# A change to a kernel

A Trainium2 kernel in raw Bass. Each change is traced through the code before it is run; then its result is given, and at the end why.

## The inputs

From the reference program:

~~~python
kernel_name = 'mk_prb_d1_jaxref_r4_5bc7a8'
_drawn_inputs = setup_inputs
def setup_inputs(seed: int=0):
    np.random.seed(seed)
    _w = jnp.asarray
    def _L0_attn_setup():
        import jax, jax.numpy as jnp
        import numpy as np
        D_MODEL = 256
        N_HEADS = 16
        D_HEAD = D_MODEL // N_HEADS
        WIN = 64
        NEG_INF = -1e+30
        def _band_mask(nb: int):
            ti = jnp.arange(WIN)[:, None]
            tj = jnp.arange(2 * WIN)[None, :]
            base = (tj >= ti + 1) & (tj <= ti + WIN)
            first = base & (tj >= WIN)
            rest = jnp.broadcast_to(base, (nb - 1, WIN, 2 * WIN))
            return jnp.concatenate([first[None], rest], axis=0)
        key = jax.random.key(seed)
        k1, k2, k3 = jax.random.split(key, 3)
        B, L = (4, 1024)
        x = jax.random.normal(k1, (B, L, D_MODEL), dtype=jnp.float32)
        w_qkv = jax.random.normal(k2, (D_MODEL, 3 * D_MODEL), dtype=jnp.float32) * (1.0 / np.sqrt(D_MODEL))
        w_out = jax.random.normal(k3, (D_MODEL, D_MODEL), dtype=jnp.float32) * (1.0 / np.sqrt(D_MODEL))
        return {'x': x, 'w_qkv': w_qkv, 'w_out': w_out}
    _L0_attn_in = _L0_attn_setup()
    def _L0_ffn_setup():
        import jax, jax.numpy as jnp
        import numpy as np
        E = 8
        K = 2
        CAP_FACTOR = 1.0
        key = jax.random.key(seed)
        k0, k1, k2, k3 = jax.random.split(key, 4)
        B, S, M, H = (4, 512, 256, 1024)
        x = jax.random.normal(k0, (B, S, M), jnp.float32)
        wg = jax.random.normal(k1, (M, E), jnp.float32) * 0.02
        w1 = jax.random.normal(k2, (E, M, H), jnp.float32) * 0.02
        b1 = jnp.zeros((E, H), jnp.float32)
        w2 = jax.random.normal(k3, (E, H, M), jnp.float32) * 0.02
        b2 = jnp.zeros((E, M), jnp.float32)
        return {'x': x, 'wg': wg, 'w1': w1, 'b1': b1, 'w2': w2, 'b2': b2}
    _L0_ffn_in = _L0_ffn_setup()
    _d = {'L0_attn_x': _L0_attn_in['x'], 'L0_attn_w_qkv': _L0_attn_in['w_qkv'], 'L0_attn_w_out': _L0_attn_in['w_out'], 'L0_ffn_wg': _L0_ffn_in['wg'], 'L0_ffn_w1': _L0_ffn_in['w1'], 'L0_ffn_b1': _L0_ffn_in['b1'], 'L0_ffn_w2': _L0_ffn_in['w2'], 'L0_ffn_b2': _L0_ffn_in['b2']}
    _x0 = _d['L0_attn_x']
    _d['L0_attn_x'] = jax.random.normal(jax.random.fold_in(jax.random.key(seed), 1), (4, 1024, 256), dtype=_x0.dtype)
    del _x0
    return _d
def setup_inputs(seed=0):
    import zlib
    import numpy as np
    out = dict(_drawn_inputs(seed))
    spreads = {'L0_ffn_b1': (0.0, 0.1), 'L0_ffn_b2': (0.0, 0.1)}
    factors = {}
    for name, (base, spread) in spreads.items():
        noise = np.random.default_rng([zlib.crc32(name.encode()), seed]).standard_normal(out[name].shape)
        drawn = base * np.exp(spread * noise) if base else spread * noise
        out[name] = jnp.asarray(drawn.astype(out[name].dtype))
    for name, factor in factors.items():
        out[name] = (out[name] * factor).astype(out[name].dtype)
    return out
~~~

## The kernel

This version passes the check below. Parts that the changes do not touch are left out, as marked.

~~~python
import concourse.bass as bass
from concourse import mybir
from contextlib import ExitStack
fp32 = mybir.dt.float32
fp32r = mybir.dt.float32r
bf16 = mybir.dt.bfloat16
u32 = mybir.dt.uint32
i32 = mybir.dt.int32
ALU = mybir.AluOpType
ACT = mybir.ActivationFunctionType
AX = mybir.AxisListType
P = 128
B, L, D = 4, 1024, 256
N = B * L
KD = D // P
NT = N // P
E, K, H = 8, 2, 1024
CAP = K * N // E
HC = H // P
ST = CAP // P
HALF = CAP // 2
NH, DH, WIN = 16, 16, 64
# ... lines 23 to 28 left out
def alone(eng, sem, value):
    eng.wait_ge(sem, value)
    eng.sem_inc(Mem.passed, 1)
def split_products(pe, out, pairs, n_start=True, n_stop=True):
    last, n = None, 3 * len(pairs)
# ... lines 34 to 39 left out
def norm_phase(nc, m, x, xn_dram, wg, b1, w_qkv, w_out, w1):
    G, C = 4, 4
    TURNS = NT // (G * C)
    ctx = ExitStack()
    with ctx:
        sb = lambda n, s, d: ctx.enter_context(nc.sbuf_tensor(n, s, d))
        sem = lambda n: ctx.enter_context(nc.semaphore(n))
        ps = lambda n: ctx.enter_context(nc.psum_tensor(n, [P, 512], fp32))
        each = lambda n: [sem(f"{n}{c}") for c in range(C)]
        xin = [sb(f"n_xin{c}", [P, TURNS * G, D], fp32) for c in range(C)]
        xnb = [sb(f"n_xn{c}", [P, TURNS * G, D], fp32) for c in range(C)]
        stats = sb("n_stats", [P, TURNS * C, G, 6], fp32)
        total, gap, spread, gap2, mean, var, std, rstd, shift = (
            sb(f"n_{n}", [P, TURNS * C, G], fp32)
            for n in ("total", "gap", "spread", "gap2", "mean", "var", "std", "rstd", "shift"))
        warm = sb("n_warm", [P, 512], bf16)
        warm_out = sb("n_warm_out", [P, 1], fp32)
        WARM = 20
        PAIRS = TURNS * C // 2
        ROOTS_AT = (1, 3, 4)
        ON_DVE = [((0,), (0, 1))] * (PAIRS - 1) + [((0, 1, 2), (0, 1, 2))]
# ... lines 61 to 67 stand in the diff
        psT = [ps(f"n_psT{i}") for i in range(4)]
        psL, psX, psB = ps("n_psL"), ps("n_psX"), ps("n_psB")
        x_in = [sem(f"n_x_in{i}") for i in range(TURNS * C)]
        norm_done, xn_out = each("n_norm_done"), sem("n_xn_out")
        wg_in, w_in, weights_in, warm_set = sem("n_wg_in"), sem("n_w_in"), sem("n_weights_in"), sem("n_warm_set")
# ... lines 73 to 79 stand in the diff
        xv = x.rearrange("b (t p) d -> p (b t) d", p=P)
        xnv = xn_dram.rearrange("(t p) d -> p t d", p=P)
        block = ctx.enter_context(nc.Block())
        TD = KD * C
        def normalise(eng, n, tiles):
            i, c = n // C, n % C
            for j in tiles:
                eng.tensor_scalar(xnb[c][:, i * G + j, :], xin[c][:, i * G + j, :], mean[:, n, j:j + 1], rstd[:, n, j:j + 1],
                                  ALU.subtract, ALU.mult).then_inc(norm_done[c], 1)
        @block.sync
        def _(sp):
            for i in range(TURNS):
                for c in range(C):
                    t = (i * C + c) * G
                    sp.dma_start(xin[c][:, i * G:(i + 1) * G, :], xv[:, t:t + G, :]).then_inc(x_in[i * C + c], 16)
            sp.dma_start(m.raw_qkv[:, :, :], w_qkv.rearrange("(k p) n -> p k n", p=P)).then_inc(weights_in, 16)
            sp.dma_start(m.raw_out[:, :, :], w_out.rearrange("(k p) n -> p k n", p=P)).then_inc(weights_in, 16)
            sp.dma_start(m.raw1[:, :, :], w1[0].rearrange("(k p) h -> p k h", p=P)).then_inc(weights_in, 16)
            for i in range(TURNS):
                for c in range(C):
                    sp.wait_ge(norm_done[c], G * (i + 1))
                    t = (i * C + c) * G
                    sp.dma_start(xnv[:, t:t + G, :], xnb[c][:, i * G:(i + 1) * G, :]).then_inc(xn_out, 16)
            sp.wait_ge(weights_in, 48)
            sp.wait_ge(xn_out, 16 * TURNS * C)
        @block.gpsimd
        def _(pool):
            pool.memset(m.eye[:, :], 0.0).then_inc(made, 1)
            pool.wait_ge(made, 1)
            pool.affine_select(out=m.eye[:, :], in_=m.eye[:, :], compare_op=ALU.not_equal, fill=1.0,
                               base=0, pattern=[[-1, P]], channel_multiplier=1).then_inc(consts, 1)
            pool.memset(m.mask[:, :, :], 0.0).then_inc(made, 1)
            n = 2
            for sign in (1, -1):
                pool.wait_ge(made, n)
                for first in range(2):
                    for s in range(2):
                        part = m.mask[s * WIN:(s + 1) * WIN, first, :]
                        pool.affine_select(out=part, in_=part, compare_op=ALU.is_ge, fill=NEG,
                                           base=-1 if sign == 1 else WIN, pattern=[[sign, 2 * WIN]],
                                           channel_multiplier=-sign).then_inc(made, 1)
                        n += 1
            pool.wait_ge(made, n)
            pool.memset(m.mask[:, 1, 0:WIN], NEG)
            for q in range(PAIRS):
# ... lines 125 to 144 stand in the diff
                ins.then_inc(chain, 1)
                dve.wait_ge(chain, value)
            def statistics(n):
                dve.wait_ge(x_in[n], 16)
                for j in range(G):
                    ins = dve.bn_stats(stats[:, n, j, :], xin[n % C][:, n // C * G + j, :])
                return ins
            def variances(q, ins):
                pair = slice(2 * q, 2 * q + 2)
                link(ins, 3 * q + 1)
                even = lambda k: stats[:, pair, :, k]
                dve.tensor_tensor(total[:, pair, :], even(1), even(4), ALU.add)
                dve.tensor_tensor(gap[:, pair, :], even(1), even(4), ALU.subtract)
                link(dve.tensor_tensor(spread[:, pair, :], even(2), even(5), ALU.add), 3 * q + 2)
                dve.tensor_scalar(mean[:, pair, :], total[:, pair, :], 0.5, None, ALU.mult)
                link(dve.scalar_tensor_tensor(gap2[:, pair, :], gap[:, pair, :], 0.25, gap[:, pair, :], ALU.mult, ALU.mult),
                     3 * q + 3)
                dve.scalar_tensor_tensor(var[:, pair, :], spread[:, pair, :], 1.0 / D, gap2[:, pair, :], ALU.mult, ALU.add)\
                    .then_inc(var_done, 1)
            def finish(q):
# ... lines 165 to 168 left out
                dve.scalar_tensor_tensor(shift[:, pair, :], mean[:, pair, :], -1.0, rstd[:, pair, :], ALU.mult, ALU.mult)\
# ... lines 170 to 174 left out
            dve.memset(psL[:, :], 0.0).then_inc(consts, 1)
            for q in range(PAIRS):
                statistics(2 * q)
                if q:
                    finish(q - 1)
                variances(q, statistics(2 * q + 1))
            finish(PAIRS - 1)
            dve.wait_ge(consts, 3)
# ... lines 183 to 190 stand in the diff
            dve.tensor_copy(m.b1T[:, :], psB[:, 0:E * HC])
        @block.scalar
        def _(act):
            act.dma_start(wgs[:, :, :], wg.rearrange("(k p) e -> p k e", p=P)).then_inc(wg_in, 16)
            act.dma_start(raw_b1[:, :], b1.rearrange("e (c p) -> (e c) p", p=P)).then_inc(w_in, 16)
            act.sem_inc(xT_done, 4)
            act.sem_inc(lT_copied, 1)
            act.sem_inc(l_copied, 1)
# ... lines 199 to 204 left out
            def scaled(q):
                act.wait_ge(rstd_done, q + 1)
                for h in range(2):
                    n = 2 * q + h
                    i, c = n // C, n % C
                    for j in ON_ACT[q][h]:
                        act.activation(xnb[c][:, i * G + j, :], xin[c][:, i * G + j, :], ACT.Identity,
                                       scale=rstd[:, n, j:j + 1], bias=shift[:, n, j:j + 1]).then_inc(norm_done[c], 1)
            def logits_out(i):
                act.wait_ge(lT_done, i + 2)
                act.activation(lT[:, :], psL[:, :], ACT.Copy).then_inc(lT_copied, 1)
            def logits_in(i):
                act.wait_ge(l_done, i + 1)
                act.activation(m.logits[:, i * C * G:(i + 1) * C * G, :].rearrange("p (c j) e -> p j c e", c=C),
                               psX[:, :].rearrange("p (j c r) -> p j c r", j=G, c=C)[:, :, :, 0:E],
                               ACT.Copy).then_inc(l_copied, 1)
            roots(0)
            for n in range(TURNS * C):
                i, c = n // C, n % C
                if n % 2 == 0:
                    scaled(n // 2)
                if c == 0 and i:
# ... lines 227 to 237 stand in the diff
            logits_in(TURNS - 1)
        @block.tensor
        def _(pe):
            pe.wait_ge(warm_set, 1)
            for _ in range(WARM):
                pe.matmul(psB[:, :], warm[:, 0:P], warm[:, :], start=True, stop=True)
            pe.sem_inc(t_done, TD)
            pe.sem_inc(lT_done, 1)
            pe.wait_ge(consts, 3)
            pe.wait_ge(wg_in, 16)
            for i in range(TURNS):
                for c in range(C):
                    pe.wait_ge(norm_done[c], G * (i + 1))
                    pe.wait_ge(xT_done, i * TD + KD * (c + 1))
                    for k in range(KD):
                        for j in range(G):
                            last = pe.transpose(psT[c % 2 * 2 + k][:, j * P:(j + 1) * P],
                                                xnb[c][:, i * G + j, k * P:(k + 1) * P], m.eye[:, :])
                        last.then_inc(t_done, 1)
                pe.wait_ge(xT_done, 4 + (i + 1) * TD)
# ... lines 258 to 264 stand in the diff
                pe.wait_ge(l_copied, i + 1)
                for j in range(G):
                    last = pe.transpose(psX[:, j * P:(j + 1) * P], lT[:, j * P:(j + 1) * P], m.eye[:, :])
                last.then_inc(l_done, 1)
            pe.wait_ge(w_in, 16)
            pe.transpose(psB[:, 0:E * HC], raw_b1[:, :], m.eye[0:E * HC, 0:E * HC]).then_inc(b1_t, 1)
def route_phase(nc, m, xn_dram, w2, b2):
    C = K * NT
    ctx = ExitStack()
    with ctx:
        sb = lambda n, s, d: ctx.enter_context(nc.sbuf_tensor(n, s, d))
        sem = lambda n: ctx.enter_context(nc.semaphore(n))
        ps = lambda n: ctx.enter_context(nc.psum_tensor(n, [P, 512], fp32))
        t8 = lambda n: sb(n, [P, NT, E], fp32)
        tc = lambda n, d=fp32: sb(n, [P, C], d)
        shifted, ex, rest, tmp, tmp2 = t8("r_sh"), t8("r_ex"), t8("r_rest"), t8("r_t"), t8("r_t2")
        warm = sb("r_warm", [P, 1], fp32)
        top, second, den = (sb(f"r_{n}", [P, NT], fp32) for n in ("top", "second", "den"))
        eid8 = sb("r_eid8", [P, K, NT], fp32)
        topv = sb("r_topv", [P, K, NT], fp32)
        OHb = sb("r_OHb", [P, C, E], bf16)
        cum = sb("r_cum", [P, C, E], fp32)
        pos8 = sb("r_pos8", [P, C, E], fp32)
        keep = tc("r_keep")
        pos, valid, kept, over, base = tc("r_pos"), tc("r_valid"), tc("r_kept"), tc("r_over"), tc("r_base")
        dint, abint, abf = tc("r_di", i32), sb("r_abi", [P, 2, C], i32), sb("r_abf", [P, 2, C], bf16)
        tri = sb("r_tri", [P, P], bf16)
        ones = sb("r_onesb", [P, P], bf16)
        zeros = sb("r_zeros", [P, P], bf16)
# ... lines 294 to 303 stand in the diff
        xTh, xTl = m.xTh0, m.xTl0
        psA = [ps(f"r_psA{i}") for i in range(2)]
        item_done, item_free = sem("r_item_done"), sem("r_item_free")
        consts = sem("r_consts")
        chain = sem("r_chain")
        sh_done = sem("r_sh_done")
        ex_done = sem("r_ex_done")
        oh_done = sem("r_oh_done")
# ... lines 312 to 318 stand in the diff
        assert C // R == UT
        wide = lambda t, g, n: t[:, g * R:(g + 1) * R].unsqueeze(1).broadcast_to([P, n, R])
        @block.sync
        def _(sp):
            sp.dma_start(m.raw2[:, :, :], w2[0].rearrange("(c p) d -> p c d", p=P)).then_inc(late_in, 16)
# ... lines 324 to 330 left out
        def _(pool):
            it = dict(allow_small_or_imprecise_dtypes=True)
            pool.iota(iota_e8[:, :], pattern=[[1, E]], base=-E, channel_multiplier=0, **it).then_inc(consts, 1)
            pool.iota(iota_p[:, :], pattern=[[1, 1]], base=0, channel_multiplier=1, **it).then_inc(consts, 1)
            pool.memset(zeros[:, :], 0.0).then_inc(consts, 1)
            pool.memset(ones[:, :], 1.0).then_inc(consts, 1)
            pool.wait_ge(consts, 4)
# ... lines 338 to 360 stand in the diff
                    for s in range(2):
                        ins = act.activation(m.q0[:, n // 2, :, s, :],
                                             psA[n % 2][:, :].rearrange("p (n t) -> p n t", t=WIN),
                                             ACT.Copy, scale=m.parity[:, s:s + 1])
                else:
                    ins = act.activation(m.k0[:, n // 2, WIN:WIN + UL], psA[n % 2][:, :], ACT.Copy)
                ins.then_inc(item_free, 1)
            for g in range(C // R):
# ... lines 369 to 377 stand in the diff
        @block.tensor
        def _(pe):
            pe.wait_ge(consts, CONSTS)
            pe.wait_ge(oh_done, 1)
            flat = OHb[:, :, :].rearrange("p c e -> p (c e)")
            pe.matmul(pre_ps[:, :], tri[:, :], flat, start=True, stop=True)
            pe.matmul(tot_ps[:, :], ones[:, :], flat, start=True, stop=True).then_inc(sums_done, 1)
            for n in range(4):
# ... lines 386 to 388 left out
                split_products(pe, psA[n % 2][:, :],
                               [(m.wqkv_h[:, k, w], m.wqkv_l[:, k, w], xTh[:, k, :], xTl[:, k, :])
                                for k in range(KD)]).then_inc(item_done, 1)
            pe.matmul(tab_ps[:, 0:2 * E * ST], zeros[:, :], zeros[:, :], start=True, stop=False)
            for g in range(C // R):
                pe.wait_ge(item_free, 4 + g - 1)
                tile, vc = slice(g * P, (g + 1) * P), slice(2 * D, 3 * D)
                split_products(pe, psA[g % 2][:, 0:D],
                               [(xTh[:, k, tile], xTl[:, k, tile], m.wqkv_h[:, k, vc], m.wqkv_l[:, k, vc])
                                for k in range(KD)]).then_inc(item_done, 1)
                for part in (hot_b, hot_tile, hot_place):
# ... lines 400 to 406 stand in the diff
        def _(dve):
            count = [0]
            def link(ins):
                count[0] += 1
                ins.then_inc(chain, 1)
                dve.wait_ge(chain, count[0])
            tokb = lambda t: t.unsqueeze(2).broadcast_to([P, NT, E])
            expb = lambda t: t.unsqueeze(1).broadcast_to([P, NT, E])
            ids = expb(iota_e8[:, :])
            hot = lambda k: OHb[:, k * NT:(k + 1) * NT, :]
            link(dve.tensor_reduce(top[:, :], m.logits[:, :, :], AX.X, ALU.max))
            ins = dve.tensor_tensor(shifted[:, :, :], m.logits[:, :, :], tokb(top[:, :]), ALU.subtract)
            ins.then_inc(sh_done, 1)
            dve.wait_ge(sh_done, 1)
            dve.wait_ge(consts, 1)
            link(dve.scalar_tensor_tensor(tmp[:, :, :], shifted[:, :, :], 0.0, ids, ALU.is_equal, ALU.mult))
# ... lines 423 to 425 left out
            link(dve.scalar_tensor_tensor(rest[:, :, :], hot(0), -4.0, ex[:, :, :], ALU.mult, ALU.add))
            link(dve.tensor_reduce(second[:, :], rest[:, :, :], AX.X, ALU.max))
            link(dve.tensor_tensor(tmp[:, :, :], rest[:, :, :], tokb(second[:, :]), ALU.is_equal))
            link(dve.tensor_tensor(tmp2[:, :, :], tmp[:, :, :], ids, ALU.mult))
            link(dve.tensor_reduce(eid8[:, 1, :], tmp2[:, :, :], AX.X, ALU.min))
            dve.tensor_tensor(hot(1), ids, tokb(eid8[:, 1, :]), ALU.is_equal).then_inc(oh_done, 1)
            link(dve.tensor_scalar(den[:, :], second[:, :], 1.0, None, ALU.add))
            link(dve.reciprocal(topv[:, 0, :], den[:, :]))
            link(dve.tensor_tensor(topv[:, 1, :], second[:, :], topv[:, 0, :], ALU.mult))
# ... lines 435 to 438 left out
            for e in range(E):
                ins = dve.tensor_tensor_scan(cum[:, :, e], keep[:, :], tot[:, :, e], 0.0, ALU.mult, ALU.add)
            link(ins)
            link(dve.tensor_tensor(flat(pos8[:, :, :]), flat(cum[:, :, :]), pre_ps[:, :], ALU.add))
            link(dve.tensor_tensor(cum[:, :, :], pos8[:, :, :], OHb[:, :, :], ALU.mult))
            link(dve.tensor_reduce(pos[:, :], cum[:, :, :], AX.X, ALU.add))
            dve.tensor_scalar(over[:, :], pos[:, :], float(CAP), 2.0 * E * CAP, ALU.is_ge, ALU.mult)
            link(dve.scalar_tensor_tensor(base[:, :], eid8[:, :, :].rearrange("p k t -> p (k t)"), float(CAP), pos[:, :],
                                          ALU.mult, ALU.add))
            link(dve.scalar_tensor_tensor(dint[:, :], base[:, :], float(E * CAP), over[:, :], ALU.add, ALU.add))
            dve.tensor_single_scalar(abint[:, 0, :], dint[:, :], 7, ALU.arith_shift_right)
            link(dve.tensor_single_scalar(abint[:, 1, :], dint[:, :], P - 1, ALU.bitwise_and))
            link(dve.tensor_copy(abf[:, :, :], abint[:, :, :]))
            for g in range(C // R):
                if g >= 2:
# ... lines 454 to 459 stand in the diff
            link(dve.tensor_tensor(kept[:, :], pos[:, :], valid[:, :], ALU.mult))
# ... lines 461 to 466 stand in the diff
                                          ALU.mult, ALU.add))
def moe_phase(nc, m, xn_dram, w1, w2, y_dram):
    YR, FR = len(m.y_out), 4
    ctx = ExitStack()
    with ctx:
        sb = lambda n, s, d: ctx.enter_context(nc.sbuf_tensor(n, s, d))
        sem = lambda n: ctx.enter_context(nc.semaphore(n))
        ps = lambda n: ctx.enter_context(nc.psum_tensor(n, [P, 512], fp32))
        raw1, raw2, w1h, w1l = m.raw1, m.raw2, m.w1h, m.w1l
        w2h, w2l = sb("m_w2h", [P, HC, D], fp32r), sb("m_w2l", [P, HC, D], fp32r)
        idx = sb("m_idx", [P, ST], u32)
        xg = [sb(f"m_xg{j}", [P, D], fp32) for j in range(ST)]
# ... lines 479 to 484 left out
        psT = [ps(f"m_psT{i}") for i in range(2)]
        raw1_in, raw2_in, xnr_in = sem("m_raw1_in"), sem("m_raw2_in"), sem("m_xnr_in")
        w1h_done, w1l_done, w2h_done, w2l_done = (sem(f"m_{n}") for n in ("w1h_d", "w1l_d", "w2h_d", "w2l_d"))
        idx_done = sem("m_idx_done")
        xg_in = [sem(f"m_xg_in{j}") for j in range(ST)]
        t_done = sem("m_t_done")
# ... lines 491 to 509 left out
        def _(sp):
# ... lines 511 to 513 left out
            sp.sem_inc(raw1_in, 16)
            sp.sem_inc(raw2_in, 16)
            def body(e, last):
                if not last:
                    alone(sp, w1h_done, e + 1)
                    alone(sp, w1l_done, e + 1)
                    sp.dma_start(raw1[:, :, :], w1v[:, bass.ds((e + 1) * KD, KD), :]).then_inc(raw1_in, 16)
                    alone(sp, w2h_done, (e + 1) * HC)
                    alone(sp, w2l_done, (e + 1) * HC)
                    sp.dma_start(raw2[:, :, :], w2v[:, bass.ds((e + 1) * HC, HC), :]).then_inc(raw2_in, 16)
                for s in range(ST):
                    alone(sp, yb_done, e * ST + s + 3)
                    sp.dma_start(yv[:, bass.ds(e * ST + s, 1), :], yb[:, s % YR:s % YR + 1, :]).then_inc(y_out[s % YR], 16)
            experts(sp, body)
            sp.wait_ge(xnr_in, 16)
# ... lines 529 to 541 stand in the diff
                    alone(pool, y_done, (e + 1) * ST)
                alone(pool, raw2_in, (e + 1) * 16)
                for c in range(HC):
                    if c > 2:
                        alone(pool, hl_done, e * U + FR + 2 * c - 4)
                    pool.tensor_copy(w2h[:, c, :], raw2[:, c, :]).then_inc(w2h_done, 1)
                    alone(pool, w2h_done, e * HC + c + 1)
                    pool.tensor_tensor(w2l[:, c, :], raw2[:, c, :], w2h[:, c, :].bitcast(fp32), ALU.subtract)\
# ... lines 550 to 556 left out
        def _(act):
            def w1_high(e):
                act.wait_ge(raw1_in, (e + 1) * 16)
                act.activation(w1h[:, :, :], raw1[:, :, :], ACT.Copy).then_inc(w1h_done, 1)
            def x_high(e, groups):
                for g in groups:
                    act.wait_ge(t_done, e * TG + g + 1)
                    act.activation(xh[:, g % KD, (g // KD) * HALF:(g // KD + 1) * HALF], psT[g % 2][:, :], ACT.Copy)\
                        .then_inc(xh_done, 1)
            act.sem_inc(w1h_done, 1)
            x_high(0, range(KD))
            def body(e, last):
                for u in range(U):
                    act.wait_ge(f_done, e * U + u + 1)
                    alone(act, hl_done, e * U + u + 1)
                    bias = m.b1T[:, bass.ds(e * HC + u % HC, 1)]
                    act.activation(hf[:, u % FR, :], psF[u % 4][:, :], ACT.Relu, bias=bias)
                    if u == 0:
                        alone(act, y_done, (e + 1) * ST)
# ... lines 576 to 584 left out
        def _(dve):
            def w1_low(e):
                dve.wait_ge(w1h_done, e + 1)
                dve.tensor_tensor(w1l[:, :, :], raw1[:, :, :], w1h[:, :, :].bitcast(fp32), ALU.subtract)\
                    .then_inc(w1l_done, 1)
            def x_low(e, groups):
                for g in groups:
                    k, half = g % KD, g // KD
                    dve.wait_ge(xh_done, e * TG + g + 1)
                    dve.tensor_tensor(xl[:, k, half * HALF:(half + 1) * HALF], psT[g % 2][:, :],
                                      xh[:, k, half * HALF:(half + 1) * HALF].bitcast(fp32), ALU.subtract)\
                        .then_inc(xl_done, 1)
            def y_row(e, s):
                dve.wait_ge(y_done, (e + 1) * ST + s + 1)
                dve.wait_ge(y_out[s % YR], 16 * (ST // YR * e + s // YR + 1))
                dve.tensor_tensor(yb[:, s % YR:s % YR + 1, :], psY[s % 2][:, 0:D].unsqueeze(1),
                                  m.b2b[:, bass.ds(e, 1), :], ALU.add).then_inc(yb_done, 1)
            dve.sem_inc(hl_done, FR)
# ... lines 603 to 609 stand in the diff
                    dve.wait_ge(hh_done, e * U + u + 1)
                    dve.tensor_tensor(hl[:, u // HC, u % HC, :], hf[:, u % FR, :],
                                      hh[:, u // HC, u % HC, :].bitcast(fp32), ALU.subtract).then_inc(hl_done, 1)
                    if u in LATE:
                        x_low(e, (LATE[u],))
                for s in range(ST):
                    y_row(e, s)
                    if s == 1 and not last:
                        w1_low(e + 1)
# ... lines 619 to 622 left out
        def _(pe):
            def transposes(e, groups):
                for g in groups:
                    k, half = g % KD, g // KD
                    pe.wait_ge(xl_done, e * TG + g + 1)
                    for j in range(ST // 2):
                        if k == 0:
                            pe.wait_ge(xg_in[half * ST // 2 + j], (e + 1) * 16)
                        last = pe.transpose(psT[g % 2][:, j * P:(j + 1) * P],
                                            xg[half * ST // 2 + j][:, k * P:(k + 1) * P], m.eye[:, :])
# ... lines 633 to 639 stand in the diff
                for u in range(U):
                    half, c = u // HC, u % HC
                    if c == 0:
                        pe.wait_ge(xl_done, e * TG + 2 + KD * (half + 1))
                    pe.wait_ge(hl_done, e * U + u + 1)
                    cols = slice(half * HALF, (half + 1) * HALF)
                    split_products(pe, psF[u % 4][:, :],
                                   [(w1h[:, k, c * P:(c + 1) * P], w1l[:, k, c * P:(c + 1) * P],
# ... lines 648 to 652 left out
                for s in range(ST):
                    half, j = s // (ST // 2), s % (ST // 2)
                    if j == 0:
                        pe.wait_ge(hl_done, e * U + FR + HC * (half + 1))
                    pe.wait_ge(yb_done, e * ST + s + 1)
# ... lines 658 to 663 left out
def attention_phase(nc, m, x, xn_dram, y_dram, out):
    UT = L // 2 // P
    UL = UT * P
    UB = UL // WIN
# ... lines 668 to 683 left out
    for i, (kind, _) in enumerate(ITEMS):
# ... lines 685 to 690 left out
    PR, PTR, YG = 8, 8, 4
    GRP = 4
    ctx = ExitStack()
    with ctx:
        sb = lambda n, s, d: ctx.enter_context(nc.sbuf_tensor(n, s, d))
        sem = lambda n: ctx.enter_context(nc.semaphore(n))
        ps = lambda n: ctx.enter_context(nc.psum_tensor(n, [P, 512], fp32))
# ... lines 698 to 714 left out
        idx = [sb(f"a_idx{u}", [P, K, UT], u32) for u in range(2)]
# ... lines 716 to 728 left out
        t_done, pT_done = two("a_t_done"), two("a_pT_done")
        pv_done = sem("a_pv_done")
        o_even, o_free, o_high, o_low = (sem(f"a_o_{n}") for n in ("even", "free", "high", "low"))
        res_in, res_out = two("a_res_in"), two("a_res_out")
        idx_done = sem("a_idx_done")
# ... lines 734 to 771 left out
        def _(sp):
            sp.sem_inc(xn_in, 32)
            sp.sem_inc(shift_in, 16)
# ... lines 775 to 780 left out
            def store(b, u, i, first, last):
                for j in (i - 1, i):
                    alone(sp, item_free[j % 2], count(b, u, j, first, last) + 1)
                sp.dma_start(ov[:, bass.ds(b * 2 * UT + (u - 1) * UT, UT), :], res[1 - u][:, :, :])\
                    .then_inc(res_out[1 - u], 16)
            def body(b, first, last):
                for u in range(2):
                    end = last and u == 1
                    if not end:
                        if not (first and u == 0):
                            alone(sp, s_done, (b * 2 + u) * STEPS)
                        sp.dma_start(kT[1 - u][:, :, 0:WIN], kT[u][:, :, UL:UL + WIN]).then_inc(halo_in, 16)
                    if not last:
                        alone(sp, item_done[1], count(b, u, 1, first, last) + 1)
                        sp.dma_start(xnr[:, :, :], xnv[:, bass.ds(b * 2 * UT + (u + 2) * UT, UT), :])\
                            .then_inc(xn_in, 16)
                    if not (first and u == 0):
                        store(b, u, O_FIRST + UT - 1, first, last)
                        if not end:
                            alone(sp, res_out[1 - u], 16 * (b + u))
                            sp.dma_start(res[1 - u][:, :, :], xv[:, bass.ds(b * 2 * UT + (u + 1) * UT, UT), :])\
                                .then_inc(res_in[1 - u], 16)
                    if not end:
                        for i in (NI - 2, NI - 1):
                            alone(sp, item_free[i % 2], count(b, u, i, first, last) + 1)
# ... lines 806 to 814 left out
        def _(pool):
            slots = m.slots[:, :].rearrange("p (k t) -> p k t", k=K)
            pool.tensor_copy(idx[0][:, :, :], slots[:, :, 0:UT]).then_inc(idx_done, 1)
            for r in range(len(m.y_out)):
                pool.wait_ge(m.y_out[r], 16 * (E * ST // len(m.y_out) + 1))
            def body(b, first, last):
                for t in range(BS):
                    u, s, r = t // STEPS, t % STEPS, t % PR
                    alone(pool, rsum_done, b * BS + t + 1)
                    for j in range(BLK):
                        e = pr[:, r, j, :]
                        pool.tensor_scalar(e, e, rsum[:, r, j:j + 1], 0.0, ALU.mult, ALU.add).then_inc(norm_done, 1)
                    if s == 0:
                        alone(pool, idx_done, b * 2 + u + 1)
                    if s % 2 == 0:
                        i = s // 2
                        if not (first and u == 0 and i < YG):
                            alone(pool, acc, (b * 2 + u) * K * UT + i - YG + 1)
                        pool.indirect_dma_start(yg[i % YG][:, :], None, y_dram,
                                                bass.IndirectOffsetOnAxis(ap=idx[u][:, i % K, i // K:i // K + 1],
                                                                          axis=0)).then_inc(yg_in[i % YG], 16)
                    if s == STEPS // 2 and not (last and u == 1):
                        pool.tensor_copy(idx[1 - u][:, :, :],
                                         slots[:, :, bass.ds(b * 2 * UT + (u + 1) * UT, UT)]).then_inc(idx_done, 1)
            batches(pool, body, lambda b: None)
        @block.scalar
        def _(act):
            def read_item(kind, j, u, n, bank):
# ... lines 843 to 845 left out
                if kind == "x":
                    act.activation(xTh[:, j, :], psA[bank][:, :], ACT.Copy).then_inc(x_high, 1)
                elif kind == "q":
                    for s in range(2):
                        ins = act.activation(qz[u][:, j, :, s, :], psA[bank][:, :].rearrange("p (n t) -> p n t", n=UB),
                                             ACT.Copy, scale=parity[:, s:s + 1])
                    ins.then_inc(item_free[bank], 1)
                else:
                    act.activation(va[u][:, j, :], psA[bank][:, 0:D], ACT.Copy).then_inc(item_free[bank], 1)
            for i in range(2):
                act.sem_inc(item_free[i], PRO // 2)
            act.sem_inc(x_high, KD)
            def steps(b, ts, first, last):
                for t in ts:
                    g = lagged(t, LAG_O, first)
                    if g is not None and g < BS and g % GRP == GRP - 1:
# ... lines 862 to 865 left out
                        act.activation(of[:, r, :, :], group_out()[:, :, 0, :], ACT.Copy, scale=parity[:, 0:1])\
                            .then_inc(o_even, 1)
                    g = lagged(t, LAG_O + 1, first)
                    if g is not None and g % GRP == GRP - 1:
                        act.wait_ge(o_free, b * (BS // GRP) + g // GRP + 1)
                        act.activation(o_cols(oTh, g), of[:, g // GRP % 2, :, :], ACT.Copy).then_inc(o_high, 1)
# ... lines 872 to 877 left out
                    if t < BS:
                        r = t % PR
                        for j in range(BLK):
                            act.wait_ge(max_done, (b * BS + t) * BLK + j + 1)
                            e = pr[:, r, j, :]
                            act.activation(e, e, ACT.Exp, scale=-1.0, bias=nmax[:, r, j:j + 1],
# ... lines 884 to 887 left out
        def _(dve):
            def read_item(kind, j, u, n, bank, xh_count):
                if kind == "x":
                    dve.wait_ge(x_high, xh_count)
                    dve.tensor_tensor(xTl[:, j, :], psA[bank][:, :], xTh[:, j, :].bitcast(fp32), ALU.subtract)\
# ... lines 893 to 896 left out
            def steps(b, ts, first, last):
                for t in ts:
                    if t < BS:
                        r = t % PR
                        if not (first and t < PR):
                            dve.wait_ge(t_done[t % 2], b * STEPS + (t - PR) // 2 + 1)
                        alone(dve, s_done, b * BS + t + 1)
                        for j in range(BLK):
                            band = 1 if t < STEPS and t // GRP % 2 == 0 and j == 0 else 0
                            dve.tensor_tensor_reduce(
                                out=pr[:, r, j, :], in0=psS[bank_of[t % 4]][:, j * P:(j + 1) * P],
                                in1=m.mask[:, band, :], scale=-(DH ** -0.5), scalar=BIG,
                                op0=ALU.add, op1=ALU.min, accum_out=nmax[:, r, j:j + 1]).then_inc(max_done, 1)
# ... lines 910 to 915 left out
                    if g is not None and g < BS:
                        dve.wait_ge(t_done[g % 2], b * STEPS + g // 2 + 1)
# ... lines 918 to 928 left out
                    if g is not None and g < BS and g % 2 == 0:
# ... lines 930 to 934 left out
                        dve.wait_ge(yg_in[i % YG], 16 * (ub * (K * UT // YG) + i // YG + 1))
                        if k == 1:
                            dve.wait_ge(acc, ub * K * UT + i)
                        dve.scalar_tensor_tensor(res[u][:, tile, :], yg[i % YG][:, :],
                                                 m.gates[:, bass.ds(ub * UT + k * NT + tile, 1)],
                                                 res[u][:, tile, :], ALU.mult, ALU.add).then_inc(acc, 1)
                    g = lagged(t, LAG_O, first)
                    if g is not None and g < BS and g % GRP == GRP - 1:
                        r = g // GRP % 2
                        dve.wait_ge(o_even, b * (BS // GRP) + g // GRP + 1)
                        dve.scalar_tensor_tensor(of[:, r, :, :], group_out()[:, :, 1, :], parity[:, 1:2],
                                                 of[:, r, :, :], ALU.mult, ALU.add).then_inc(o_free, 1)
                    g = lagged(t, LAG_O + 1, first)
                    if g is not None and g % GRP == GRP - 1:
                        dve.wait_ge(o_high, b * (BS // GRP) + g // GRP + 1)
                        dve.tensor_tensor(o_cols(oTl, g), of[:, g // GRP % 2, :, :], o_cols(oTh, g).bitcast(fp32),
                                          ALU.subtract).then_inc(o_low, 1)
# ... lines 952 to 962 left out
        def _(pe):
            def product(kind, j, u, n, bank, xn_count, o_count, parts):
# ... lines 965 to 975 left out
                for part in parts:
# ... lines 977 to 984 left out
                    xT = lambda low: xTl if low else xTh
# ... lines 986 to 995 left out
            for i in range(2):
                pe.sem_inc(item_done[i], PRO // 2)
            def scores(b, t, first):
# ... lines 999 to 1008 left out
                for j in range(BLK):
                    blk = half * BLK + j
                    for i in range(2):
                        c = (s + i) % GRP
                        rows = slice(32 * c, 32 * c + 32)
                        ins = pe.matmul(psS[bank_of[(t + i) % 4]][:, j * P:(j + 1) * P],
                                        qz[u][rows, mt, blk, :, :].rearrange("p s t -> p (s t)"),
                                        kT[u][rows, mt, blk * WIN:blk * WIN + 2 * WIN], start=True, stop=True)
                        if j == BLK - 1:
                            ins.then_inc(s_done, 1)
            def steps(b, ts, first, last):
                for t in ts:
                    g = lagged(t, LAG_T, first)
                    if g is not None and g < BS:
# ... lines 1023 to 1025 left out
                        for j in range(BLK):
                            ins = pe.transpose(psP[g % 2][:, j * P:(j + 1) * P], pr[:, g % PR, j, :], m.eye[:, :])
                        ins.then_inc(t_done[g % 2], 1)
                    g = lagged(t, LAG_V, first)
                    if g is not None and g < BS and g % GRP == GRP - 1:
# ... lines 1031 to 1038 left out
                        for j in range(BLK):
                            blk = half * BLK + j
                            v = (va if blk % 2 else vs)[g // STEPS % 2]
                            for c in range(GRP):
                                heads = slice(mt * P + 32 * c, mt * P + 32 * (c + 1))
                                ins = pe.matmul(psO[32 * c:32 * (c + 1), j * P:(j + 1) * P],
                                                v[:, blk // 2, heads], pT[:, (g - GRP + 1 + c) % PTR, j, :],
                                                start=True, stop=True)
                        ins.then_inc(pv_done, 1)
# ... lines 1048 to 1062 left out
def build(nc, x, w_qkv, w_out, wg, w1, b1, w2, b2, out):
    ctx = ExitStack()
    with ctx:
        sb = lambda n, s, d: ctx.enter_context(nc.sbuf_tensor(n, s, d))
# ... lines 1067 to 1070 left out
        m.eye = sb("eye", [P, P], fp32)
        m.mask = sb("mask", [P, 2, 2 * WIN], fp32)
        m.logits = sb("logits", [P, NT, E], fp32)
        m.wqkv_h, m.wqkv_l = sb("wqkv_h", [P, KD, 3 * D], fp32r), sb("wqkv_l", [P, KD, 3 * D], fp32r)
        m.wout_h, m.wout_l = sb("wout_h", [P, KD, D], fp32r), sb("wout_l", [P, KD, D], fp32r)
        m.gates = sb("gates", [P, K * NT], fp32)
        m.slots = sb("slots", [P, K * NT], u32)
        m.token_of = sb("token_of", [P, E * ST], u32)
# ... lines 1079 to 1086 left out
        with ExitStack() as inner:
            m.b1T = inner.enter_context(nc.sbuf_tensor("b1T", [P, E * HC], fp32))
            m.b2b = inner.enter_context(nc.sbuf_tensor("b2b", [P, E, D], fp32))
            m.raw1 = inner.enter_context(nc.sbuf_tensor("raw1", [P, KD, H], fp32))
            m.raw2 = inner.enter_context(nc.sbuf_tensor("raw2", [P, HC, D], fp32))
            m.w1h = inner.enter_context(nc.sbuf_tensor("w1h", [P, KD, H], fp32r))
            m.w1l = inner.enter_context(nc.sbuf_tensor("w1l", [P, KD, H], fp32r))
            with ExitStack() as early:
                m.raw_qkv = early.enter_context(nc.sbuf_tensor("raw_qkv", [P, KD, 3 * D], fp32))
                m.xTh0 = early.enter_context(nc.sbuf_tensor("xTh0", [P, KD, L // 2], fp32r))
                m.xTl0 = early.enter_context(nc.sbuf_tensor("xTl0", [P, KD, L // 2], fp32r))
                m.raw_out = early.enter_context(nc.sbuf_tensor("raw_out", [P, KD, D], fp32))
# ... lines 1099 to 1119 left out
~~~

## The check

Each version is built for the chip and then run in the instruction-level simulator with its race detector on. The run must end, and the outputs must be finite and agree with the reference within bounds. A version can fail by a data race, a semaphore race, a deadlock, NaN or inf, wrong values, a read of memory that it has not written, or a refusal by the build. The simulator fills memory that was never written with NaN and refuses most reads of bytes that still belong to an earlier tile.

## Change 1, to the kernel above

~~~diff
--- before.py
+++ after.py
@@ -61,7 +61,8 @@
         ON_ACT = [((1, 2), (2,))] * (PAIRS - 1) + [((), (3,))]
         ON_POOL = [((3,), (3,))] * (PAIRS - 1) + [((3,), ())]
         eps = sb("n_eps", [P, 1], fp32)
-        xT = sb("n_xT", [P, C, KD, G * P], fp32)
+        xT = sb("n_xT", [P, C + 1, KD, G * P], fp32)
+        T_OF = lambda n: n if n <= C else n - C
         lT = sb("n_lT", [P, G * P], fp32)
         wgs = sb("n_wg", [P, KD, E], fp32)
         raw_b1 = sb("n_rawb1", [E * HC, P], fp32)
@@ -73,7 +74,7 @@
         consts, made, chain = sem("n_consts"), sem("n_made"), sem("n_chain")
         var_done, std_done, rstd_done = sem("n_var_done"), sem("n_std_done"), sem("n_rstd_done")
         recip_done = sem("n_recip_done")
-        x0_high, x0_low, w_high = sem("n_x0_high"), sem("n_x0_low"), sem("n_w_high")
+        w_high = sem("n_w_high")
         t_done, xT_done = sem("n_t_done"), sem("n_xT_done")
         lT_done, lT_copied, l_done, l_copied = sem("n_lT_done"), sem("n_lT_copied"), sem("n_l_done"), sem("n_l_copied")
         b1_t = sem("n_b1_t")
@@ -125,20 +126,10 @@
                 pool.wait_ge(rstd_done, q + 1)
                 for h in range(2):
                     normalise(pool, 2 * q + h, ON_POOL[q][h])
-                if q == 0:
-                    pool.wait_ge(xT_done, 4 + KD)
-                    pool.tensor_copy(m.xTh0[:, :, :], xT[:, 0, :, :]).then_inc(x0_high, 1)
-                elif q == 1:
-                    pool.wait_ge(x0_high, 1)
-                    for k in range(KD):
-                        ins = pool.tensor_tensor(m.xTl0[:, k, :], xT[:, 0, k, :], m.xTh0[:, k, :].bitcast(fp32),
-                                                 ALU.subtract)
-                    ins.then_inc(x0_low, 1)
-                elif q == 2:
-                    pool.wait_ge(weights_in, 48)
-                    pool.tensor_copy(m.wqkv_h[:, :, :], m.raw_qkv[:, :, :]).then_inc(w_high, 1)
-                    pool.tensor_copy(m.wout_h[:, :, :], m.raw_out[:, :, :]).then_inc(w_high, 1)
-            pool.tensor_copy(m.w1h[:, :, :], m.raw1[:, :, :]).then_inc(w_high, 1)
+            pool.wait_ge(weights_in, 48)
+            pool.tensor_copy(m.wqkv_h[:, :, :], m.raw_qkv[:, :, :]).then_inc(w_high, 1)
+            pool.wait_ge(xT_done, 4 + KD)
+            pool.tensor_copy(m.xTh0[:, :, :], xT[:, 0, :, :]).then_inc(w_high, 1)
         @block.vector
         def _(dve):
             def link(ins, value):
@@ -183,8 +174,7 @@
             for s in range(2):
                 dve.tensor_reduce(m.parity[:, s:s + 1],
                                   m.eye[:, :].rearrange("p (g s d) -> p s g d", s=2, d=DH)[:, s], AX.XY, ALU.add)
-            for n, (low, raw, high_part) in enumerate([(m.wqkv_l, m.raw_qkv, m.wqkv_h), (m.wout_l, m.raw_out, m.wout_h),
-                                                       (m.w1l, m.raw1, m.w1h)]):
+            for n, (low, raw, high_part) in enumerate([(m.wqkv_l, m.raw_qkv, m.wqkv_h), (m.xTl0, xT[:, 0], m.xTh0)]):
                 dve.wait_ge(w_high, n + 1)
                 dve.tensor_tensor(low[:, :, :], raw[:, :, :], high_part[:, :, :].bitcast(fp32), ALU.subtract)
             dve.wait_ge(b1_t, 1)
@@ -227,11 +217,9 @@
                     logits_out(i - 1)
                 if n in ROOTS_AT:
                     roots(n // 2 + 1)
-                if n == C:
-                    act.wait_ge(x0_low, 1)
                 for k in range(KD):
                     act.wait_ge(t_done, (i + 1) * TD + c * KD + k + 1)
-                    act.activation(xT[:, c, k, :], psT[c % 2 * 2 + k][:, :], ACT.Copy).then_inc(xT_done, 1)
+                    act.activation(xT[:, T_OF(n), k, :], psT[c % 2 * 2 + k][:, :], ACT.Copy).then_inc(xT_done, 1)
                 if c == 1 and i:
                     logits_in(i - 1)
             logits_out(TURNS - 1)
@@ -258,7 +246,7 @@
                 pe.wait_ge(lT_copied, i + 1)
                 for k in range(KD):
                     for c in range(C):
-                        last = pe.matmul(psL[32 * c:32 * c + E, :], wgs[:, k, :], xT[:, c, k, :],
+                        last = pe.matmul(psL[32 * c:32 * c + E, :], wgs[:, k, :], xT[:, T_OF(i * C + c), k, :],
                                          start=(k == 0), stop=(k == KD - 1))
                 last.then_inc(lT_done, 1)
                 pe.wait_ge(lT_copied, i + 2)
@@ -294,10 +282,11 @@
         iota_e8 = sb("r_iota_e8", [P, E], fp32)
         iota_p = sb("r_iota_p", [P, 1], fp32)
         iota_b = sb("r_iota_b", [P, P, 16], bf16)
-        R, PT = 16, 6
+        R = 16
+        iota_t = sb("r_iota_t", [P, K, NT], bf16)
         ohB = sb("r_ohB", [P, 2, P, R], bf16)
         ohA = sb("r_ohA", [P, 2, E * ST, R], bf16)
-        ohV = sb("r_ohV", [P, 2, R, 2, E * ST], bf16)
+        ohV = sb("r_ohV", [P, 2, 2, E * ST, R], bf16)
         tabp = sb("r_tabp", [P, E * ST], fp32)
         pre_ps, tot_ps, tab_ps = ps("r_pre"), ps("r_tot"), ps("r_tab")
         UT, UL = L // 2 // P, L // 2
@@ -312,7 +301,7 @@
         sums_done = sem("r_sums")
         hot_a, hot_b, hot_tile, hot_place = (sem(f"r_hot_{n}") for n in ("a", "b", "tile", "place"))
         late_in = sem("r_late_in")
-        hot_used = sem("r_hot_used")
+        hot_used, wout_high = sem("r_hot_used"), sem("r_wout_high")
         tab_done = sem("r_tab_done")
         block = ctx.enter_context(nc.Block())
         CONSTS = 7
@@ -338,23 +327,18 @@
             pool.affine_select(out=tri[:, :], in_=zeros[:, :], compare_op=ALU.is_gt, fill=-1.0, base=0,
                                pattern=[[1, P]], channel_multiplier=-1).then_inc(consts, 1)
             pool.memset(keep[:, :], 1.0).then_inc(consts, 1)
+            pool.iota(iota_t[:, :, :], pattern=[[0, K], [1, NT]], base=0, channel_multiplier=0, **it)
             pool.iota(iota_b[:, :, :], pattern=[[1, P], [0, R]], base=0, channel_multiplier=0, **it).then_inc(consts, 1)
             pool.memset(m.k0[:, :, 0:WIN], 0.0)
             pool.memset(m.vs0[0:WIN, 0, :], 0.0)
-            for g in range(C // R):
-                pool.wait_ge(hot_a, g + 1)
-                if g >= 2:
-                    pool.wait_ge(hot_used, g - 1)
-                for r in range(PT):
-                    ins = pool.tensor_scalar(ohV[:, g % 2, r, 0, :], ohA[:, g % 2, :, r], float((g * R + r) % NT), 0.0,
-                                             ALU.mult, ALU.add)
-                ins.then_inc(hot_tile, 1)
         @block.scalar
         def _(act):
             act.wait_ge(consts, 2)
             act.activation(warm[:, :], iota_p[:, :], ACT.Exp, scale=0.0)
             act.wait_ge(sh_done, 1)
             act.activation(ex[:, :, :], shifted[:, :, :], ACT.Exp).then_inc(ex_done, 1)
+            act.activation(m.w1h[:, :, :], m.raw1[:, :, :], ACT.Copy)
+            act.activation(m.wout_h[:, :, :], m.raw_out[:, :, :], ACT.Copy).then_inc(wout_high, 1)
             for n in range(4):
                 act.wait_ge(item_done, n + 1)
                 if n % 2 == 0:
@@ -369,9 +353,7 @@
                 act.wait_ge(hot_a, g + 1)
                 if g >= 2:
                     act.wait_ge(hot_used, g - 1)
-                for r in range(PT, R):
-                    act.activation(ohV[:, g % 2, r, 0, :], ohA[:, g % 2, :, r], ACT.Copy, scale=float((g * R + r) % NT))
-                act.activation(ohV[:, g % 2, :, 1, :], ohA[:, g % 2, :, :].rearrange("p a r -> p r a"), ACT.Copy, scale=iota_p[:, 0:1])\
+                act.activation(ohV[:, g % 2, 1, :, :], ohA[:, g % 2, :, :], ACT.Copy, scale=iota_p[:, 0:1])\
                     .then_inc(hot_place, 1)
                 act.wait_ge(item_done, 4 + g + 1)
                 act.activation(m.va0[:, g, :], psA[g % 2][:, 0:D], ACT.Copy).then_inc(item_free, 1)
@@ -400,7 +382,7 @@
                     pe.wait_ge(part, g + 1)
                 for r in range(R):
                     last = pe.matmul(tab_ps[:, 0:2 * E * ST], ohB[:, g % 2, :, r],
-                                     ohV[:, g % 2, r, :, :].rearrange("p a c -> p (a c)"), start=False, stop=False)
+                                     ohV[:, g % 2, :, :, r].rearrange("p a c -> p (a c)"), start=False, stop=False)
                 last.then_inc(hot_used, 1)
             pe.matmul(tab_ps[:, 0:2 * E * ST], zeros[:, :], zeros[:, :], start=False, stop=True).then_inc(tab_done, 1)
         @block.vector
@@ -454,6 +436,10 @@
                     dve.wait_ge(hot_used, g - 1)
                 dve.tensor_tensor(ohA[:, g % 2, :, :], iota_b[:, 0:E * ST, :],
                                   wide(abf[:, 0, :], g, E * ST), ALU.is_equal).then_inc(hot_a, 1)
+                dve.wait_ge(hot_a, g + 1)
+                dve.tensor_tensor(ohV[:, g % 2, 0, :, :], ohA[:, g % 2, :, :],
+                                  wide(iota_t[:, :, :].rearrange("p k t -> p (k t)"), g, E * ST), ALU.mult)\
+                    .then_inc(hot_tile, 1)
                 dve.tensor_tensor(ohB[:, g % 2, :, :], iota_b[:, :, :], wide(abf[:, 1, :], g, P), ALU.is_equal).then_inc(hot_b, 1)
             link(dve.tensor_scalar(valid[:, :], pos[:, :], float(CAP), None, ALU.is_lt))
             dve.tensor_tensor(m.gates[:, :], topv[:, :, :].rearrange("p k t -> p (k t)"), valid[:, :], ALU.mult)
@@ -461,6 +447,8 @@
             link(dve.scalar_tensor_tensor(base[:, :], eid8[:, :, :].rearrange("p k t -> p (k t)"), float(CAP), kept[:, :],
                                           ALU.mult, ALU.add))
             link(dve.tensor_scalar(m.slots[:, :], base[:, :], float(E * CAP), None, ALU.add))
+            dve.wait_ge(wout_high, 1)
+            dve.tensor_tensor(m.wout_l[:, :, :], m.raw_out[:, :, :], m.wout_h[:, :, :].bitcast(fp32), ALU.subtract)
             dve.wait_ge(tab_done, 1)
             link(dve.tensor_copy(tabp[:, :], tab_ps[:, E * ST:2 * E * ST]))
             link(dve.scalar_tensor_tensor(m.token_of[:, :], tab_ps[:, 0:E * ST], float(P), tabp[:, :],
@@ -529,13 +517,14 @@
         @block.gpsimd
         def _(pool):
             def gathers(e, first):
+                rows = m.token_of if first else idx
                 if not first:
                     alone(pool, t_done, e * TG)
-                pool.tensor_copy(idx[:, :], m.token_of[:, bass.ds(e * ST, ST)]).then_inc(idx_done, 1)
-                alone(pool, idx_done, e + 1)
+                    pool.tensor_copy(idx[:, :], m.token_of[:, bass.ds(e * ST, ST)]).then_inc(idx_done, 1)
+                    alone(pool, idx_done, e)
                 for j in range(ST):
                     pool.indirect_dma_start(xg[j][:, :], None, xn_dram,
-                                            bass.IndirectOffsetOnAxis(ap=idx[:, j:j + 1], axis=0))\
+                                            bass.IndirectOffsetOnAxis(ap=rows[:, j:j + 1], axis=0))\
                         .then_inc(xg_in[j], 16)
             def split_w2(e, first):
                 if not first:
@@ -603,7 +592,7 @@
             dve.sem_inc(yb_done, 2)
             for r in range(YR):
                 dve.sem_inc(y_out[r], 16)
-            dve.sem_inc(w1l_done, 1)
+            w1_low(0)
             x_low(0, range(KD))
             def body(e, last):
                 for u in range(U):
@@ -633,7 +622,12 @@
                     last.then_inc(t_done, 1)
             pe.sem_inc(xl_done, 2)
             pe.sem_inc(y_done, ST)
-            transposes(0, range(KD))
+            for j in range(ST // 2):
+                pe.wait_ge(xg_in[j], 16)
+                for k in range(KD):
+                    last = pe.transpose(psT[k][:, j * P:(j + 1) * P], xg[j][:, k * P:(k + 1) * P], m.eye[:, :])
+                    if j == ST // 2 - 1:
+                        last.then_inc(t_done, 1)
             def body(e, last):
                 pe.wait_ge(w1h_done, e + 1)
                 pe.wait_ge(w1l_done, e + 1)
~~~

### Trace

1. The hunks in order.
- `xT` goes from C = 4 to C + 1 = 5 slots, indexed by `T_OF`.
- `x0_high` and `x0_low` are dropped.
- The norm Pool tail now copies `wqkv_h`, then `xTh0`, both on `w_high`. The copies of `wout_h` and `w1h` leave.
- The norm DVE tail makes `wqkv_l` and `xTl0`.
- Norm ACT loses the `x0_low` wait and writes `T_OF(n)`. The PE logits matmul reads `T_OF(i * C + c)`.
- Route adds `iota_t`, reorders `ohV` to [P, 2, 2, 64, 16], and adds `wout_high`.
- The route Pool loop is removed. ACT makes `w1h`, `wout_h` and the place half. PE reads the new `ohV` layout. DVE makes the tile half and `wout_l`.
- In moe the first gather uses `m.token_of`, with `idx_done` counts one lower. DVE runs `w1_low(0)`. PE's first transposes go j outer, k inner.

2. Slots of `xT`. TURNS = 32/16 = 2, so n = 0..7 maps to 0,1,2,3,4,1,2,3. Turn 0 of PE reads 0..3 after `xT_done` 12, and turn 1 reads 4,1,2,3 after 20. With `act.sem_inc(xT_done, 4)` and two per n, 12 means n = 0..3 are done and 20 means all are. Does n = 5 overwrite slot 1 too early? At n = 4 ACT runs `logits_out(0)`, waiting `lT_done` 2, which is PE's `sem_inc` of 1 plus turn 0's last matmul. The Trainium skill ("TensorE: Matmul & The Clock Gate") says matmuls complete in program order, so every turn 0 read is over. Slot 0 is written once, so the removed `x0_low` wait protected nothing that remains.

3. Space. `xT` grows by 4096 bytes per partition. The large visible norm buffers are `xin` 32 KiB, `xnb` 32 KiB, `xT` 20 KiB, `lT` 2 KiB, smaller ones about 3 KiB, and about 75 KiB of shared buffers. That is about 164 KiB. Hoisted q0, k0, va0 and vs0 would add about 21 KiB by the shapes their uses imply, giving near 185 KiB for the buffers counted here, against about 208 KiB. Their declarations are left out, but the distance is well beyond 5 KiB.

4. `xTh0` and `xTl0`. Pool waits `weights_in` 48 (three DMAs of 16, all of them) and copies `wqkv_h`. It then waits `xT_done` 6, which is 4 plus both k of n = 0, and copies slot 0. DVE waits `w_high` 1 for `wqkv_l` and 2 for `xTl0`. `xT[:, 0]` is [P, 2, 512], the shape of `xTh0`, and `raw[:, :, :]` on that view is legal. Could this deadlock? Pool's waits follow all its `normalise` calls, ACT's first copies need only PE's turn 0 transposes, and no engine waits on the new tail except DVE at its end. No cycle. All operands are in SBUF, so Pool may touch them.

5. `wout_h` and `w1h` in route. ACT reads `m.raw1` and `m.raw_out`; both arrived before SP passed `weights_in` 48 in norm, and the norm block ends before route. `raw_out` lives in `early` with `xTh0`, which route's PE reads, so it is still allocated. ACT's copies come after `ex_done` and wait for nothing new. DVE waits `wout_high` 1 before `wout_l`, so `wout_h` is finished. `w1h` carries no increment; is it read in route? No printed route line reads it. The next reader is moe, across the block end.

6. `iota_t`. It has no increment; `iota_b` behind it carries the seventh of `consts` (iota_e8, iota_p, zeros, ones, tri, keep, iota_b). May DVE read it unordered? "GPSIMD Engine Reference" warns that consecutive Pool instructions are no barrier between cores, but each core starts the next after finishing its share, and completion needs all eight. So completion of `iota_b` implies `iota_t` landed, and no Pool instruction reads it. PE waits `CONSTS` = 7 before `sums_done`; DVE's later add reads `pre_ps`, whose wait lies in omitted lines. DVE already needs `iota_b` at the same place, so that ordering also covers `iota_t`. Values 0..31 are exact in bf16.

7. Values of the tile half. Column c = k * 32 + t carries t. For g = 1, r = 3, c = 19 gives 19; for g = 2, r = 0, c = 32 gives 0; for g = 3, r = 15, c = 63 gives 31. The old factor `(g * R + r) % NT` gives 19, 0, 31. `wide(..., g, E * ST)` is [P, 64, 16], matching `ohA` and the `ohV` half. The flattened [P, 64] view slices like `abf[:, 0, :]`.

8. Layout at PE. `ohV[:, g % 2, :, :, r]` has steps 64 * 16 = 1024 for a and 16 for c, so `(a c)` merges into one step of 16 over 128 elements. Columns 0..63 are tile and 64..127 place, which agrees with `tab_ps[:, 0:E * ST]` times 128 plus `tabp`. The step of 32 bytes may cost speed, but nothing forbids it for a moving operand in SBUF.

9. Ring of two in `ohA`/`ohV`. At g = 2 DVE waits `hot_used` 1, posted by PE's last matmul of g = 0, which itself waited `hot_b`, `hot_tile` and `hot_place` at 1. So DVE's and ACT's reads of `ohA` slot 0 and PE's reads of `ohV` slot 0 are over. DVE's own read of `ohA` follows `dve.wait_ge(hot_a, g + 1)`, the fence that the Trainium skill asks for on a same-engine read-after-write ("VectorE: DVE Perf Modes"). ACT writes half 1 under the same `hot_used` wait, and the halves are disjoint. `hot_tile` has only DVE as producer now, four increments for PE's waits 1..4. At g = 3 the wait is 2, for g = 1. This closes too.

10. First gather. `rows = m.token_of` with columns 0..7 is expert 0. DVE wrote it in route through `link`, and the blocks separate them. For e = 1 the copy waits `t_done` 1 * TG, then increments `idx_done` to 1, and `alone(pool, idx_done, e)` waits 1; for e = 7 it waits 7, after seven copies. Before, the copy at e = 0 made that e + 1. Reusing `idx` at e = 2 is behind `t_done` 2 * TG, so expert 1's gathers, whose rows PE transposed, have landed. The call sites are omitted, but both counts shift together.

11. `w1_low(0)`. DVE waits `w1h_done` 1, given by `act.sem_inc(w1h_done, 1)`, reads route's `w1h` and norm's `raw1`, and increments `w1l_done` to 1. That replaces the removed increment exactly. SP overwrites `raw1` only after `alone(sp, w1l_done, 1)`, and the next ACT write of `w1h` needs that DMA's `raw1_in` 32. PE waits `w1l_done` 1 before using `w1l`. DVE's preceding `sem_inc` lines all run first, so nothing is held.

12. First transposes. j = 0..3 waits `xg_in[j]` 16, then writes psT[0] and psT[1] at column j * 128. At j = 3, k = 0 posts `t_done` 1 and k = 1 posts 2. In-order completion means psT[0] is whole at 1, when ACT reads it while PE may write psT[1], another bank. DVE reads psT[0] after `xh_done` 1. The dropped `xl_done` waits 1 and 2 were met by `pe.sem_inc(xl_done, 2)`, and the next wait, 3, needs DVE's first increment, which follows PE's transposes through ACT. No bank is reused before that.

13. Weighing. No fault found. The riskiest new access is DVE's read of `xT` slot 0 at the end of norm while later turns fill the buffer. `T_OF(n)`, never returning 0 after n = 0, closes it together with Pool's `xT_done` 6 wait. Next is the unsignalled `iota_t`, closed by `iota_b`'s increment. Remaining doubt lies in omitted lines. The forecast is a pass.

Verdict before the run: it passes the check (chance of passing: 90 in 100).

### Result

The version passed the check. It also gave the right result on a Trainium2 chip.

## Why change 1 passed

A near version read memory that it had not written, or went out of bounds:

~~~text
RuntimeError: Attempt to read data for sbuf tensor wout_l (id: 12) accessed memory that's uninitialized
~~~

From that version to this one:

~~~diff
--- before.py
+++ after.py
@@ -302,5 +302,5 @@
         hot_a, hot_b, hot_tile, hot_place = (sem(f"r_hot_{n}") for n in ("a", "b", "tile", "place"))
         late_in = sem("r_late_in")
-        hot_used = sem("r_hot_used")
+        hot_used, wout_high = sem("r_hot_used"), sem("r_wout_high")
         tab_done = sem("r_tab_done")
         block = ctx.enter_context(nc.Block())
@@ -339,5 +339,5 @@
             act.activation(ex[:, :, :], shifted[:, :, :], ACT.Exp).then_inc(ex_done, 1)
             act.activation(m.w1h[:, :, :], m.raw1[:, :, :], ACT.Copy)
-            act.activation(m.wout_h[:, :, :], m.raw_out[:, :, :], ACT.Copy)
+            act.activation(m.wout_h[:, :, :], m.raw_out[:, :, :], ACT.Copy).then_inc(wout_high, 1)
             for n in range(4):
                 act.wait_ge(item_done, n + 1)
@@ -448,4 +448,6 @@
                                           ALU.mult, ALU.add))
             link(dve.tensor_scalar(m.slots[:, :], base[:, :], float(E * CAP), None, ALU.add))
+            dve.wait_ge(wout_high, 1)
+            dve.tensor_tensor(m.wout_l[:, :, :], m.raw_out[:, :, :], m.wout_h[:, :, :].bitcast(fp32), ALU.subtract)
             dve.wait_ge(tab_done, 1)
             link(dve.tensor_copy(tabp[:, :], tab_ps[:, E * ST:2 * E * ST]))
~~~

The decisive rule comes from the message: for most reads by later code, the simulator wants the buffer to have been written under that name.

Change 1 cuts `(m.wout_l, m.raw_out, m.wout_h)` from norm's DVE list, where `dve.wait_ge(w_high, n + 1)` protected it. It also drops Pool's copy into `m.wout_h`. Some later code still reads `wout_l`, as the message shows.

The high half moves to route's ACT, `act.activation(m.wout_h[:, :, :], m.raw_out[:, :, :], ACT.Copy).then_inc(wout_high, 1)`. The low half moves to route's DVE, where `dve.wait_ge(wout_high, 1)` precedes the subtract into `m.wout_l`. One increment meets a wait for 1. `m.raw_out` arrived before norm's SP passed `sp.wait_ge(weights_in, 48)`, and the block end separates the phases.

The near version kept ACT's copy but had neither the increment nor the wait and subtract. `wout_l` then had no printed writer, and its run stopped with `sbuf tensor wout_l (id: 12) accessed memory that's uninitialized`. The subtract prevents that. The semaphore orders DVE's read of `wout_h` behind ACT's write; the subtract without that wait was not run. The message does not name the reader; it is likely attention's output product, whose lines are left out.

The trace in hindsight. The forecast was right. Step 5 decided it: `raw_out` has arrived and is still allocated, ACT writes `wout_h`, and "DVE waits `wout_high` 1 before `wout_l`". Step 13 ranked `xT` slot 0 and `iota_t` as the riskiest and passed over `wout_l`, whose writer had been removed and re-created.

One detail of step 12 is wrong. After the first transposes, the next `xl_done` wait that PE reaches is the one at u = 0 in `body`, `pe.wait_ge(xl_done, e * TG + 2 + KD * (half + 1))`, which is 4 and needs both of DVE's first increments. The wait for 3 belongs to the transposes of group 2. The conclusion that no bank is reused too early stands.

Step 3's 21 KiB for hoisted buffers rested on left-out declarations; the build settles that space sufficed. Step 6 leaned on a left-out wait before `pre_ps`, and step 10 on left-out `gathers` call sites; the pass raises no objection to either. The chip run gave the right result as well.

To carry over. When a change takes a tensor out of a shared split loop and moves its high half to another phase, check that the low half also still has a writer, ordered behind the write of the high half (here by the increment on `wout_high`; for `w1l` by the block end).
